# A change to a kernel

A Trainium2 kernel in raw Bass. Each change is traced through the code before it is run; then its result is given, and at the end why.

## The inputs

From the reference program:

~~~python
kernel_name = 'mk_prb_d1_jaxref_r8_756402'
_drawn_inputs = setup_inputs
def setup_inputs(seed: int=0):
    np.random.seed(seed)
    _w = jnp.asarray
    def _L0_attn_setup():
        import jax, jax.numpy as jnp
        import numpy as np
        HEADS = 16
        KV_HEADS = 8
        DIMS = 64
        IN_DIMS = 128
        B, S = (2, 256)
        def rope(x):
            seq_len, dim = (x.shape[-2], x.shape[-1])
            thetas = 1.0 / 1250 ** (jnp.arange(0, dim, 2) / dim)
            ang = jnp.arange(1, seq_len + 1)[:, None] * thetas[None, :]
            cos, sin = (jnp.cos(ang), jnp.sin(ang))
            xe, xo = (x[..., ::2], x[..., 1::2])
            real = xe * cos - xo * sin
            imag = xe * sin + xo * cos
            return jnp.stack([real, imag], axis=-1).reshape(x.shape)
        key = jax.random.key(seed)
        k1, k2, k3, k4, k5 = jax.random.split(key, 5)
        q = jax.random.normal(k1, (B, S, IN_DIMS), dtype=jnp.float32)
        sd = 1.0 / np.sqrt(IN_DIMS)
        Wq = jax.random.normal(k2, (IN_DIMS, HEADS * DIMS), dtype=jnp.float32) * sd
        Wk = jax.random.normal(k3, (IN_DIMS, KV_HEADS * DIMS), dtype=jnp.float32) * sd
        Wv = jax.random.normal(k4, (IN_DIMS, KV_HEADS * DIMS), dtype=jnp.float32) * sd
        Wo = jax.random.normal(k5, (HEADS * DIMS, IN_DIMS), dtype=jnp.float32) / np.sqrt(HEADS * DIMS)
        return {'q': q, 'Wq': Wq, 'Wk': Wk, 'Wv': Wv, 'Wo': Wo}
    _L0_attn_in = _L0_attn_setup()
    def _L0_ffn_setup():
        import jax, jax.numpy as jnp
        import numpy as np
        DIM = 128
        HIDDEN = 384
        SCALE = 1.0 / 127.0
        def _dequant(w_int, dtype):
            return w_int.astype(dtype) * jnp.asarray(SCALE, dtype)
        key = jax.random.key(seed)
        k_x, k_g, k_u, k_d = jax.random.split(key, 4)
        x = jax.random.normal(k_x, (4, 256, DIM), dtype=jnp.float32)
        w_gate = jax.random.randint(k_g, (HIDDEN, DIM), -127, 128, dtype=jnp.int32)
        w_up = jax.random.randint(k_u, (HIDDEN, DIM), -127, 128, dtype=jnp.int32)
        w_down = jax.random.randint(k_d, (DIM, HIDDEN), -127, 128, dtype=jnp.int32)
        return {'x': x, 'w_gate': w_gate, 'w_up': w_up, 'w_down': w_down}
    _L0_ffn_in = _L0_ffn_setup()
    _d = {'L0_attn_q': _L0_attn_in['q'], 'L0_attn_Wq': _L0_attn_in['Wq'], 'L0_attn_Wk': _L0_attn_in['Wk'], 'L0_attn_Wv': _L0_attn_in['Wv'], 'L0_attn_Wo': _L0_attn_in['Wo'], 'L0_ffn_w_gate': _L0_ffn_in['w_gate'], 'L0_ffn_w_up': _L0_ffn_in['w_up'], 'L0_ffn_w_down': _L0_ffn_in['w_down']}
    _x0 = _d['L0_attn_q']
    _d['L0_attn_q'] = jax.random.normal(jax.random.fold_in(jax.random.key(seed), 1), (4, 1024, 128), dtype=_x0.dtype)
    del _x0
    return _d
def setup_inputs(seed=0):
    import zlib
    import numpy as np
    out = dict(_drawn_inputs(seed))
    spreads = {}
    factors = {'L0_attn_Wq': 8.0, 'L0_attn_Wk': 8.0, 'L0_attn_Wv': 8.0, 'L0_attn_Wo': 8.0}
    for name, (base, spread) in spreads.items():
        noise = np.random.default_rng([zlib.crc32(name.encode()), seed]).standard_normal(out[name].shape)
        drawn = base * np.exp(spread * noise) if base else spread * noise
        out[name] = jnp.asarray(drawn.astype(out[name].dtype))
    for name, factor in factors.items():
        out[name] = (out[name] * factor).astype(out[name].dtype)
    return out
~~~

## The kernel

This version passes the check below. Parts that the changes do not touch are left out, as marked.

~~~python
import numpy as np
import concourse.bass as bass
from concourse import mybir
from contextlib import ExitStack
B, S, D = 4, 1024, 128
HEADS, DIMS = 16, 64
E = DIMS // 2
HG = 4
G = HEADS // HG
STEPS = B * G
UNITS = 2 * STEPS
HALF = S // 2
KT = S // 128
QT = HALF // 128
HID = 384
HT = HID // 128
NT = B * S // 128
SPLIT_K = 3 * E
SCORE_K = SPLIT_K + 2
RING = 4
EPS = 1e-5
TILES = HG * QT
PACKS = 2 * (3 * HG + 1)
UNITS_B = UNITS // B
CHUNKS = B * S // HALF
FF = CHUNKS * HT
SCALE = float(np.float32(1.0 / 127.0))
GROUPS = [slice(0, KT), slice(KT, NT)]
TILES_AT = {n: 1 for n in range(5, 5 + TILES)}
PROJECT_AT = {12: 2, 18: 3}
TRANSPOSE_AT = {HT * c - 2: c for c in range(2, CHUNKS)}
NE = HG
INVERT_AFTER = 9
def build(nc, x, tables, w_qkv, wo_even, wo_odd, w_gu, w_down, ident_in, out):
    F32, F32R, I32 = mybir.dt.float32, mybir.dt.float32r, mybir.dt.int32
    ALU, ACT, AX = mybir.AluOpType, mybir.ActivationFunctionType, mybir.AxisListType
    NW = w_qkv.shape[2]
    NB = NW // 128
    xT_dram = nc.dram_tensor("xT_scratch", (128, 2, B * S), F32, kind="Internal").ap()
    w_dram = nc.dram_tensor("w_scratch", (128, G, 2, NW), F32, kind="Internal").ap()
    y_dram = nc.dram_tensor("y_scratch", (128, NT, D), F32, kind="Internal").ap()
    ctx = ExitStack()
    with ctx:
        def keep(name, shape, dt=F32, scope=ctx):
            return scope.enter_context(nc.sbuf_tensor(name, shape, dt))
        def sem(name):
            return ctx.enter_context(nc.semaphore(name))
        ident = keep("ident", [128, 128])
        ones = keep("ones", [128, E])
# ... lines 50 to 57 left out
        wo_stage = [keep(f"wo_stage{n}", [128, D]) for n in range(2)]
# ... lines 59 to 61 left out
        o_raw = keep("o_raw", [128, HALF])
        den = keep("den", [128, HALF])
        den_inv = keep("den_inv", [128, QT, HG])
        y_part = keep("y_part", [128, HALF])
        o_norm = keep("o_norm", [128, HALF])
        y_acc = keep("y_acc", [128, KT, D])
        qk_pack = [None, None]
# ... lines 69 to 72 left out
        qk_pack[0] = keep("qk_pack0", [128, 2, 2, HG, HALF], F32R)
# ... lines 74 to 80 left out
        qk_pack[1] = keep("qk_pack1", [128, 2, 2, HG, HALF], F32R)
        with ExitStack() as early:
            xT_hl = keep("xT_hl", [128, 2, B * S], F32R, early)
        prob = keep("prob", [128, RING, HG, HALF])
        with ExitStack() as early:
            x_all = keep("x_all", [128, NT, D], F32, early)
        prob_sum = keep("prob_sum", [128, 2, HG, HALF])
# ... lines 88 to 96 left out
        bank_o = ctx.enter_context(nc.psum_tensor("bank_o", [128, 512], F32))
        bank_m = ctx.enter_context(nc.psum_tensor("bank_m", [128, 512], F32))
        bank_s = ctx.enter_context(nc.psum_tensor("bank_s", [128, 2, 512], F32))
        scores = ctx.enter_context(nc.psum_tensor("scores", [128, 4, 512], F32))
        where = [bank_o, bank_s[:, 0, :]] + (CHUNKS - 2) * [scores[:, 2, :]]
        x0_in, x_in, w_in, ffn_in, wo_loaded = sem("x0_in"), sem("x_in"), sem("w_in"), sem("ffn_in"), sem("wo_loaded")
        x0_saved = sem("x0_saved")
        w_saved, xT_saved, wg_in, xb_in, table_in = (sem("w_saved"), sem("xT_saved"), sem("wg_in"),
            sem("xb_in"), sem("table_in"))
        y_saved, y_in = [sem(f"y_saved{n}") for n in range(4)], sem("y_in")
        head_packed, v_packed = [sem(f"head_packed{h}") for h in range(HG)], sem("v_packed")
        packed, max_packed, wo_in, out_done = sem("packed"), sem("max_packed"), sem("wo_in"), sem("out_done")
        stats_done, aggr_done, var_done, sqrt_done = sem("stats_done"), sem("aggr_done"), sem("var_done"), sem("sqrt_done")
        newton, xn_done, xT_ready, xT_hi, xT_lo = sem("newton"), sem("xn_done"), sem("xT_ready"), sem("xT_hi"), sem("xT_lo")
        w_hi, w_lo, filled, gu_f, gu_hi, gu_lo, wo_done = (sem("w_hi"), sem("w_lo"), sem("filled"), sem("gu_f"),
                                                          sem("gu_hi"), sem("gu_lo"), sem("wo_done"))
        gate_ready, up_ready, silu_done, hid_done = sem("gate_ready"), sem("up_ready"), sem("silu_done"), sem("hid_done")
        down_ready, down_read, yf_done, rstd_done = sem("down_ready"), sem("down_read"), sem("yf_done"), sem("rstd_done")
        proj_ready, rope_read, rope_done, hi_done, lo_done, v_staged = (sem("proj_ready"), sem("rope_read"),
            sem("rope_done"), sem("hi_done"), sem("lo_done"), sem("v_staged"))
        max_ready, max_read, max_hi, max_lo, maxT_ready, maxT_read = (sem("max_ready"), sem("max_read"),
            sem("max_hi"), sem("max_lo"), sem("maxT_ready"), sem("maxT_read"))
        score_ready, prob_ready, pv_done, pair_done, sum_done, den_ready = (sem("score_ready"),
            sem("prob_ready"), sem("pv_done"), sem("pair_done"), sem("sum_done"), sem("den_ready"))
        o_read, den_read, denT_ready, inv_done, inv_spread, inv_ready = (sem("o_read"), sem("den_read"),
            sem("denT_ready"), sem("inv_done"), sem("inv_spread"), sem("inv_ready"))
        o_done, y_ready, y_read, y_added = sem("o_done"), sem("y_ready"), sem("y_read"), sem("y_added")
        block = ctx.enter_context(nc.Block())
        def at_least(eng, s, n):
            if isinstance(n, int) and n <= 0:
                return
            eng.wait_ge(s, n)
        def is_first(u):
            return isinstance(u, int) and u == 0
        def pairs_of_steps(body):
            for i in range(STEPS // 2):
                body(i, i == STEPS // 2 - 1)
        def is_second(u):
            return isinstance(u, int) and u <= 1
        def capped(n, most):
            return min(n, most) if isinstance(n, int) else n
        @block.sync
        def _(sp):
            sp.dma_start(x_all[:, 0:KT, :], x[0].rearrange("(n p) d -> p n d", p=128)).then_inc(x0_in, 16)
            sp.dma_start(ident[:], ident_in).then_inc(w_in, 16)
            sp.dma_start(w_raw[:].rearrange("p g c m -> p g (c m)"), w_qkv.rearrange("g p n -> p g n")).then_inc(w_in, 16)
            sp.dma_start(wgu_int[:], w_gu).then_inc(ffn_in, 16)
            sp.dma_start(wdn_int[:], w_down).then_inc(ffn_in, 16)
            sp.dma_start(table[:], tables[0]).then_inc(table_in, 16)
            for b in range(1, B):
                sp.dma_start(x_all[:, b * KT:(b + 1) * KT, :], x[b].rearrange("(n p) d -> p n d", p=128)).then_inc(x_in, 16)
            sp.dma_start(wo_e, wo_even).then_inc(wo_loaded, 16)
            sp.dma_start(wo_o, wo_odd).then_inc(wo_loaded, 16)
            def load_w(g):
                sp.dma_start(w_stage[:].bitcast(F32).rearrange("p a c m -> p a (c m)"),
                             w_dram[:, bass.ds(g, 1), :, :].rearrange("p g a n -> p (g a) n")).then_inc(wg_in, 16)
            def load_x(b):
                sp.dma_start(x_stage[:].bitcast(F32), xT_dram[:, :, bass.ds(b * S, S)]).then_inc(xb_in, 16)
            def load_tables(g):
                sp.dma_start(table[:].rearrange("p t c q -> p (t c q)"),
                             tables[bass.ds(g, 1)].rearrange("g p t c q -> p (g t c q)")).then_inc(table_in, 16)
            def pack_head(n, t, h, done):
                for r, parts in enumerate((slice(0, 3, 2), slice(0, 4, 3), slice(1, 3))):
                    sp.dma_start(qk_pack[n][r * E:(r + 1) * E, :, t, h, :].bitcast(F32),
                                 qk_stage[h * E:(h + 1) * E, parts, t, :].bitcast(F32)).then_inc(done, 16)
            def pack_heads(n, t):
                for h in range(HG):
                    pack_head(n, t, h, packed)
            def pack_v(n, t):
                sp.dma_start(v_sb[n][:, t * QT:(t + 1) * QT, :], v_stage[:, t * QT:(t + 1) * QT, :]).then_inc(packed, 16)
            def pack_max(v, n, t):
                sp.wait_ge(maxT_read, v + 1)
                sp.dma_start(qk_pack[n][SPLIT_K:SCORE_K, 0, t].bitcast(F32).rearrange("r h q -> r (h q)"),
                             max_rows[:]).then_inc(max_packed, 16)
            sp.wait_ge(lo_done, 4)
            sp.wait_ge(w_hi, G)
# ... lines 173 to 181 left out
            for t in range(2):
                sp.dma_start(v_sb[0][:, t * QT:(t + 1) * QT, :], v_stage[:, t * QT:(t + 1) * QT, :]).then_inc(v_packed, 16)
            sp.dma_start(w_dram, w_split[:].rearrange("p g a c m -> p g a (c m)").bitcast(F32)).then_inc(w_saved, 16)
            sp.wait_ge(xT_hi, 2)
            sp.wait_ge(xT_lo, 2)
            sp.dma_start(xT_dram[:, :, 0:S], xT_hl[:, :, 0:S].bitcast(F32)).then_inc(x0_saved, 16)
            for c in range(2, CHUNKS):
# ... lines 189 to 196 left out
                sp.wait_ge(yf_done, c - 1)
                sp.dma_start(y_dram[:, c * QT:(c + 1) * QT, :].rearrange("p n d -> p (n d)"), y_ffn[c % 4][:]).then_inc(y_saved[c % 4], 16)
            sp.wait_ge(w_saved, 16)
            sp.wait_ge(x0_saved, 16)
            sp.wait_ge(xT_saved, 16 * (B - 1))
            for n in range(4):
                sp.wait_ge(y_saved[n], 16 * len(range(n, CHUNKS, 4)) - (16 if n < 2 else 0))
            def store_out(b):
                sp.dma_start(out[bass.ds(b, 1)].rearrange("b (n p) d -> p (b n) d", p=128), y_acc[:]).then_inc(out_done, 16)
            def step(s, b, g, last_pair):
                n = g % 2
                nxt = g + 2
                new_x = not last_pair and (nxt % G == 0 or (isinstance(b, int) and (b, g) == (0, 0)))
                if not last_pair:
                    sp.wait_ge(proj_ready, 10 * s + 20)
                    if new_x:
                        load_x(b + 1 if nxt % G == 0 else b)
                if not (last_pair and n == 1):
                    at_least(sp, score_ready, 64 * s)
                    sp.wait_ge(lo_done, 4 * s + 6)
                    pack_heads(1 - n, 0)
                if not last_pair:
                    if new_x:
                        sp.wait_ge(xb_in, 16 * (b + (2 if nxt % G == 0 else 1)))
                    load_w(nxt % G)
                    sp.wait_ge(rope_done, 4 * s + 8)
                    load_tables(nxt % G)
                if not (last_pair and n == 1):
                    sp.wait_ge(v_staged, 2 * s + 3)
                    at_least(sp, pv_done, 16 * s)
                    pack_v(1 - n, 0)
                sp.dma_start(wo_stage[n][:], wo_sum[:, g, :]).then_inc(wo_in, 16)
                if not (last_pair and n == 1):
                    sp.wait_ge(lo_done, 4 * s + 8)
                    pack_heads(1 - n, 1)
                    sp.wait_ge(v_staged, 2 * s + 4)
                    pack_v(1 - n, 1)
                pack_max(2 * s + 1, n, 1)
                if g == 0 and not (isinstance(b, int) and b == 0):
                    sp.wait_ge(y_added, 2 * s)
                    store_out(b - 1)
                    sp.wait_ge(out_done, 16 * b)
                    sp.dma_start(y_acc[:], y_dram[:, bass.ds(b * KT, KT), :]).then_inc(y_in, 16)
                if not (last_pair and n == 1):
                    pack_max(2 * s + 2, 1 - n, 0)
            def batch(b, last):
                for g in range(G):
                    step(4 * b + g, b, g, last and g >= G - 2)
            for b in range(B):
                batch(b, b == B - 1)
            sp.wait_ge(y_added, UNITS)
            store_out(B - 1)
            sp.wait_ge(out_done, 16 * B)
        @block.tensor
        def _(pe):
            mm = nc.tensor.matmul
            def project(c, w, t, s, w_from=w_stage, x_from=x_stage):
                cols = slice(t * HALF, (t + 1) * HALF)
                if w_from is w_stage and c == 0:
                    pe.wait_ge(wg_in, 16 * (s - 1))
                if c % 2 == 0:
                    at_least(pe, rope_done, 2 * w + c // 2 - 1)
                else:
                    at_least(pe, rope_read, 4 * w + c - 3)
                for n, (a, r) in enumerate(((0, 0), (1, 0), (0, 1))):
                    last = mm(scores[:, c, :], w_from[:, a, c, :], x_from[:, r, cols], start=n == 0, stop=n == 2)
                last.then_inc(proj_ready, 1)
            def project_v(w, t, w_from=w_stage, x_from=x_stage, blocks=range(QT)):
                for j in blocks:
                    at = t * HALF + j * 128
                    for n, (a, r) in enumerate(((0, 0), (1, 0), (0, 1))):
                        last = mm(bank_m[:, j * 128:(j + 1) * 128], x_from[:, r, at:at + 128], w_from[:, a, 4, :],
                                  start=n == 0, stop=n == 2)
                if j == QT - 1:
                    last.then_inc(proj_ready, 1)
            def max_tile(v, m, n, t, places=2):
                at_least(pe, max_read, TILES * v + m + 1 - places)
                h = m // QT
                for c in range(2):
                    last = mm(scores[:, 2 * (m % places) + c, :], qk_pack[n][0:SPLIT_K, 0, t, h, (m % QT) * 128:(m % QT + 1) * 128],
                              qk_pack[n][0:SPLIT_K, 1, c, h, :], start=True, stop=True)
                last.then_inc(max_ready, 1)
            def transpose_max(v):
                pe.wait_ge(max_lo, v + 1)
                nc.tensor.transpose(bank_m[0:2 * TILES, 0:128], max_hl[:].rearrange("p a m -> p (a m)"), ident[:]).then_inc(maxT_ready, 1)
            def pv(u, kt, n):
                pe.wait_ge(prob_ready, NE * (KT * u + kt + 1))
                if kt == 0:
                    at_least(pe, o_read, u)
                for h in range(HG):
                    last = mm(bank_o[h * E:(h + 1) * E, :], v_sb[n][:, kt, h * E:(h + 1) * E], prob[:, kt % RING, h, :],
                              start=kt == 0, stop=kt == KT - 1)
                last.then_inc(pv_done, 1)
            def denominators(u, t):
                at_least(pe, y_read, u)
                pe.wait_ge(v_staged, capped(u + 5, UNITS))
                for h in range(HG):
                    mm(bank_m[h * E:(h + 1) * E, :], ones[:], prob[:, (KT - 1) % RING, h, :], start=True, stop=False)
                pe.wait_ge(sum_done, 5 * u + 5)
                for h in range(HG):
                    last = mm(bank_m[h * E:(h + 1) * E, :], ones[:], prob_sum[:, t, h, :], start=False, stop=True)
                last.then_inc(den_ready, 1)
            def transpose_den(u):
                pe.wait_ge(den_read, u + 1)
                for j in range(QT):
                    last = nc.tensor.transpose(bank_m[:, j * 128:(j + 1) * 128], den[:, j * 128:(j + 1) * 128], ident[:])
                last.then_inc(denT_ready, 1)
            def transpose_inv(u):
                pe.wait_ge(inv_spread, u + 1)
                for j in range(QT):
                    last = nc.tensor.transpose(bank_m[:, j * 128:(j + 1) * 128], den[:, j * 128:(j + 1) * 128], ident[:])
                last.then_inc(inv_ready, 1)
            def project_out(u, n, s):
                pe.wait_ge(o_done, u + 1)
                pe.wait_ge(wo_in, 16 * (s + 1))
                pe.wait_ge(v_staged, capped(u + 6, UNITS))
                for j in range(QT):
                    last = mm(bank_m[:, j * D:(j + 1) * D], o_norm[:, j * 128:(j + 1) * 128], wo_stage[n][:], start=True, stop=True)
                last.then_inc(y_ready, 1)
            def transpose_x(n):
                pe.wait_ge(xn_done, 4 * n + 4)
                if n > 2:
                    pe.wait_ge(xT_hi, n)
                    pe.wait_ge(xT_lo, n)
                for k in range(4):
                    last = nc.tensor.transpose(where[n][:, k * 128:(k + 1) * 128], xn[n][:, k, :], ident[:])
                last.then_inc(xT_ready, 1)
            def project_early(w):
                for c in range(4):
                    project(c, w, w % 2, w // 2, w_split[:, w // 2], xT_hl)
            def project_v_early(w):
                at_least(pe, v_staged, w)
                project_v(w, w % 2, w_split[:, w // 2], xT_hl)
# ... lines 330 to 345 left out
            def down(n):
                pe.wait_ge(hid_done, n + 1)
                if n % HT == 0:
                    at_least(pe, down_read, n // HT)
                for j in range(QT):
                    last = mm(down_bank[:, j * D:(j + 1) * D], hidden[:, n % HT, j * 128:(j + 1) * 128], wdn[:, n % HT, :],
                              start=n % HT == 0 and j == 0, stop=n % HT == HT - 1 and j == QT - 1)
                last.then_inc(down_ready, 1)
# ... lines 354 to 395 left out
            def slot(i, j, t, last_pair):
# ... lines 397 to 401 left out
                def score(kt, h):
                    at_least(pe, prob_ready, NE * (KT * u + kt) + h - 1)
                    mm(bank_s[:, h % 2, :],
                       qk_pack[j][0:SCORE_K, 1, kt // QT, h, (kt % QT) * 128:(kt % QT + 1) * 128],
                       qk_pack[j][0:SCORE_K, 0, t, h, :], start=True, stop=True).then_inc(score_ready, 1)
                def pv_pair(kt):
                    if kt > 0:
                        pv(u, kt - 2, j)
                        pv(u, kt - 1, j)
                    elif not is_first(u):
                        pv(u - 1, KT - 2, j if t == 1 else 1 - j)
                        pv(u - 1, KT - 1, j if t == 1 else 1 - j)
                def maxima():
                    if do_max:
                        m = next(tiles)
                        if m < 2:
                            pe.wait_ge(rope_done, capped(2 * u + 7 + m, 2 * UNITS))
                        max_tile(v, m, v_n, v_t)
                def project_chunk(c):
                    if not last_pair:
                        pe.wait_ge(max_read, TILES * v + TILES - 1 + c // 2)
                        project(c, w, t, s + 2)
                pe.wait_ge(max_packed, 16 * u + 16)
                if isinstance(u, int) and u == 2:
                    pe.wait_ge(filled, 3)
# ... lines 427 to 484 left out
                        project_chunk(0)
                        score(kt, 2)
                        if do_max:
                            at_least(pe, o_done, u)
                            transpose_max(v)
                        project_chunk(1)
                        score(kt, 3)
                        project_chunk(2)
                    else:
                        project_chunk(3)
                        score(kt, 1)
                        if not last_pair:
                            pe.wait_ge(maxT_read, v + 1)
                            project_v(w, t, blocks=range(QT // 2))
                        score(kt, 2)
                        if not last_pair:
                            project_v(w, t, blocks=range(QT // 2, QT))
                        score(kt, 3)
            def body(i, last_pair):
                for j in range(2):
                    for t in range(2):
                        slot(i, j, t, last_pair)
            pairs_of_steps(body)
            pv(UNITS - 1, KT - 2, 1)
            pv(UNITS - 1, KT - 1, 1)
            project_out(UNITS - 2, 1, STEPS - 1)
            denominators(UNITS - 1, 1)
            transpose_den(UNITS - 1)
            transpose_inv(UNITS - 1)
            project_out(UNITS - 1, 1, STEPS - 1)
        @block.scalar
        def _(act):
            A = nc.scalar.activation
            def stage_free(s):
                if isinstance(s, int) and s == 1:
                    for h in range(HG):
                        act.wait_ge(head_packed[h], 96)
                    act.wait_ge(v_packed, 32)
                else:
                    at_least(act, packed, 16 * PACKS * (s - 1))
            def round_hi(c, w, t, s):
                act.wait_ge(rope_done, 2 * w + c + 1)
                stage_free(s)
                nc.scalar.copy(qk_stage[:, 2 * c, t, :], rope[:, 2 * c, :]).then_inc(hi_done, 1)
            def stage_v(w, t, s):
                act.wait_ge(proj_ready, 5 * w + 5)
                stage_free(s)
                nc.scalar.copy(v_stage[:, t * QT:(t + 1) * QT, :].rearrange("p n d -> p (n d)"), bank_m[:]).then_inc(v_staged, 1)
            def read_maxT(v):
                act.wait_ge(maxT_ready, v + 1)
                at_least(act, max_packed, 16 * v)
                nc.scalar.copy(max_rows[:], bank_m[0:2 * TILES, 0:128]).then_inc(maxT_read, 1)
            def root(k):
                act.wait_ge(var_done, k + 1)
                A(rstd[:, 1, GROUPS[k]], rstd[:, 0, GROUPS[k]], ACT.Sqrt).then_inc(sqrt_done, 1)
            def round_w(g):
                nc.scalar.copy(w_split[:, g, 0], w_raw[:, g]).then_inc(w_hi, 1)
            def round_x(n):
                act.wait_ge(xT_ready, n + 1)
                nc.scalar.copy(xT_hl[:, 0, n * 512:(n + 1) * 512], where[n][:, :]).then_inc(xT_hi, 1)
# ... lines 545 to 559 left out
            def read_down(c):
                act.wait_ge(down_ready, HT * (c + 1))
                if c < 2:
                    act.wait_ge(gu_lo, 1)
                    to = y_acc[:, c * QT:(c + 1) * QT, :].rearrange("p n d -> p (n d)")
                else:
                    act.wait_ge(wo_done, 1)
                    if c >= 6:
                        act.wait_ge(y_saved[c % 4], 16)
                    to = y_ffn[c % 4][:]
                nc.scalar.copy(to, scores[:, 3, :]).then_inc(down_read, 1)
            for n in range(FF):
                act.wait_ge(gate_ready, n + 1)
# ... lines 573 to 585 left out
            read_down(CHUNKS - 1)
            def read_o(u):
                act.wait_ge(pv_done, 8 * u + 8)
                at_least(act, o_done, u)
                nc.scalar.copy(o_raw[:], bank_o[:]).then_inc(o_read, 1)
            def read_den(u):
                act.wait_ge(den_ready, u + 1)
                at_least(act, inv_ready, u)
                nc.scalar.copy(den[:], bank_m[:]).then_inc(den_read, 1)
            def spread_inv(u):
                act.wait_ge(inv_done, u + 1)
                nc.scalar.copy(den[:].rearrange("p (j h e) -> p j h e", j=QT, h=HG),
                               den_inv[:].unsqueeze(3).to_broadcast([128, QT, HG, E])).then_inc(inv_spread, 1)
            def read_y(u):
                act.wait_ge(y_ready, u + 1)
                at_least(act, y_added, u)
                nc.scalar.copy(y_part[:], bank_m[:]).then_inc(y_read, 1)
            def slot(i, j, t, last_pair):
                u, s = 4 * i + 2 * j + t, 2 * i + j
                first = is_first(u)
                staged = not (last_pair and (j, t) != (0, 0))
                for kt in range(KT):
                    if not (first and kt < RING):
                        act.wait_ge(pv_done, 8 * u + kt - 3)
                        if kt < 2:
                            act.wait_ge(pair_done, u)
                        elif kt == 2:
                            act.wait_ge(sum_done, 5 * u)
                        elif kt == 3:
                            act.wait_ge(den_ready, u)
                        elif kt < 6:
                            act.wait_ge(sum_done, 5 * u + 1)
                        else:
                            act.wait_ge(sum_done, 5 * u + kt - 4)
                    for h in range(HG):
                        act.wait_ge(score_ready, 32 * u + 4 * kt + h + 1)
                        A(prob[:, kt % RING, h, :], bank_s[:, h % 2, :], ACT.Exp).then_inc(prob_ready, 1)
                        if (kt, h) == (0, 2) and not first and staged:
                            stage_v(u + 3, 1 - t, s + 1 + t)
                        elif (kt, h) == (0, 3) and not first:
                            read_o(u - 1)
                        elif (kt, h) == (1, 1) and staged:
                            round_hi(0, u + 3, 1 - t, s + 1 + t)
                        elif (kt, h) == (1, 3) and not is_second(u):
                            read_y(u - 2)
                        elif (kt, h) == (2, 1):
                            if staged:
                                round_hi(1, u + 3, 1 - t, s + 1 + t)
                            if not first:
                                read_den(u - 1)
                        elif (kt, h) == (4, 1) and not first:
                            spread_inv(u - 1)
                        elif (kt, h) == (6, 2) and not (last_pair and j == 1 and t == 1):
                            read_maxT(u + 1)
            def body(i, last_pair):
                for j in range(2):
                    for t in range(2):
                        slot(i, j, t, last_pair)
            act.wait_ge(x0_saved, 16)
            act.wait_ge(xT_saved, 16 * (B - 1))
            pairs_of_steps(body)
            read_o(UNITS - 1)
            read_y(UNITS - 2)
            read_den(UNITS - 1)
            spread_inv(UNITS - 1)
            read_y(UNITS - 1)
        @block.vector
        def _(dve):
            V = nc.vector
            def rotate(w, t, s):
                at_least(dve, lo_done, 2 * w)
                dve.wait_ge(table_in, 16 * (s + 1))
                for k in range(2):
                    dve.wait_ge(proj_ready, 5 * w + 2 * k + 1)
                    V.tensor_tensor(scores[:, 2 * k, :], scores[:, 2 * k, :], table[:, t, 2 * k, :], ALU.mult).then_inc(rope_read, 1)
                    dve.wait_ge(proj_ready, 5 * w + 2 * k + 2)
                    V.tensor_tensor(rope[:, 2 * k + 1, :], scores[:, 2 * k + 1, :], table[:, t, 2 * k + 1, :], ALU.mult).then_inc(rope_read, 1)
                    dve.wait_ge(rope_read, 4 * w + 2 * k + 2)
                    V.tensor_tensor(rope[:, 2 * k, :], scores[:, 2 * k, :], rope[:, 2 * k + 1, :], ALU.add).then_inc(rope_done, 1)
            def reduce_tile(v, m, places=2):
                dve.wait_ge(max_ready, TILES * v + m + 1)
                at = 2 * (m % places)
                V.tensor_reduce(row_max[:, m:m + 1], scores[:, at:at + 2, :].rearrange("p c k -> p (c k)"),
                                axis=AX.X, op=ALU.max).then_inc(max_read, 1)
            def split_max(v):
                dve.wait_ge(max_read, TILES * v + TILES)
                at_least(dve, maxT_ready, v)
                V.tensor_copy(max_hl[:, 0, :].bitcast(F32R), row_max[:]).then_inc(max_hi, 1)
                dve.wait_ge(max_hi, v + 1)
                V.tensor_tensor(max_hl[:, 1, :], row_max[:], max_hl[:, 0, :], ALU.subtract).then_inc(max_lo, 1)
            V.memset(ones[:], 1.0).then_inc(filled, 1)
            def statistics(k):
                tiles = GROUPS[k]
                for n in range(tiles.start, tiles.stop):
                    V.bn_stats(stats[:, n, :], x_all[:, n, :]).then_inc(stats_done, 1)
                for n in range(tiles.start, tiles.stop):
                    dve.wait_ge(stats_done, n + 1)
                    V.bn_aggr(mean_var[:, n, :], stats[:, n, :]).then_inc(aggr_done, 1)
                dve.wait_ge(aggr_done, tiles.stop)
                V.tensor_scalar(rstd[:, 0, tiles], mean_var[:, tiles, 1], EPS, None, ALU.add).then_inc(var_done, 1)
                dve.wait_ge(sqrt_done, k + 1)
                V.reciprocal(rstd[:, 2, tiles], rstd[:, 1, tiles]).then_inc(newton, 1)
                dve.wait_ge(newton, 4 * k + 1)
                V.tensor_tensor(rstd[:, 3, tiles], rstd[:, 2, tiles], rstd[:, 2, tiles], ALU.mult).then_inc(newton, 1)
                dve.wait_ge(newton, 4 * k + 2)
                V.tensor_tensor(rstd[:, 1, tiles], rstd[:, 3, tiles], rstd[:, 0, tiles], ALU.mult).then_inc(newton, 1)
                dve.wait_ge(newton, 4 * k + 3)
                V.tensor_scalar(rstd[:, 3, tiles], rstd[:, 1, tiles], -0.5, 1.5, ALU.mult, ALU.add).then_inc(newton, 1)
                dve.wait_ge(newton, 4 * k + 4)
                V.tensor_tensor(rstd[:, 1, tiles], rstd[:, 2, tiles], rstd[:, 3, tiles], ALU.mult).then_inc(rstd_done, 1)
            def normalise_x(c):
                dve.wait_ge(rstd_done, min(c // 2, 1) + 1)
                if c >= 4:
                    dve.wait_ge(xT_ready, c - 1)
                for k in range(QT):
                    at = c * QT + k
                    V.tensor_scalar(xn[c][:, k, :], x_all[:, at, :], mean_var[:, at, 0:1], rstd[:, 1, at:at + 1],
                                    ALU.subtract, ALU.mult).then_inc(xn_done, 1)
            def low_w(g):
                dve.wait_ge(w_hi, g + 1)
                V.tensor_tensor(w_split[:, g, 1], w_raw[:, g], w_split[:, g, 0].bitcast(F32), ALU.subtract).then_inc(w_lo, 1)
            def low_x(n):
                dve.wait_ge(xT_hi, n + 1)
                V.tensor_tensor(xT_hl[:, 1, n * 512:(n + 1) * 512], where[n][:, :],
                                xT_hl[:, 0, n * 512:(n + 1) * 512].bitcast(F32), ALU.subtract).then_inc(xT_lo, 1)
# ... lines 711 to 717 left out
            dve.wait_ge(ffn_in, 32)
            V.tensor_scalar(wgu_f, wgu_int[:], SCALE, None, ALU.mult).then_inc(gu_f, 1)
            V.tensor_scalar(wdn[:], wdn_int[:], SCALE, None, ALU.mult).then_inc(gu_f, 1)
            dve.wait_ge(gu_hi, 1)
            V.tensor_tensor(wgu[:, 1], wgu_f, wgu[:, 0].bitcast(F32), ALU.subtract).then_inc(gu_lo, 1)
# ... lines 723 to 727 left out
            for n in range(FF):
                dve.wait_ge(silu_done, n + 1)
                dve.wait_ge(up_ready, n + 1)
                at_least(dve, down_ready, n + 1 - HT)
                V.tensor_tensor(hidden[:, n % HT, :], silu[:, n % 2, :], up_bank[n % 2][:, :], ALU.mult).then_inc(hid_done, 1)
                if n == 1:
                    rotate(1, 1, 0)
# ... lines 735 to 745 left out
            def pair_sum(u):
                dve.wait_ge(prob_ready, NE * (KT * u + 6))
                at_least(dve, sum_done, 5 * u - 1)
                V.tensor_tensor(prob_pair[:], prob[:, 4 % RING], prob[:, 5 % RING], ALU.add).then_inc(pair_done, 1)
            def invert(u):
                dve.wait_ge(denT_ready, u + 1)
                V.reciprocal(den_inv[:], bank_m[:].rearrange("p (j h e) -> p j h e", j=QT, h=HG)[:, :, :, 0]).then_inc(inv_done, 1)
            def normalise(u):
                dve.wait_ge(inv_ready, u + 1)
                dve.wait_ge(o_read, u + 1)
                at_least(dve, y_ready, u)
                V.tensor_tensor(o_norm[:], o_raw[:], bank_m[:], ALU.mult).then_inc(o_done, 1)
            def slot(i, j, t, last_pair):
                u = 4 * i + 2 * j + t
                do_max = not (last_pair and j == 1 and t == 1)
                if do_max:
                    for m in range(TILES):
                        reduce_tile(u + 1, m)
                        if m == INVERT_AFTER and not is_first(u):
                            invert(u - 1)
                    split_max(u + 1)
                else:
                    invert(u - 1)
                if not is_first(u):
                    normalise(u - 1)
                pair_sum(u)
                if not last_pair:
                    rotate(u + 4, t, 2 * i + j + 2)
            def body(i, last_pair):
                for j in range(2):
                    for t in range(2):
                        slot(i, j, t, last_pair)
            pairs_of_steps(body)
            invert(UNITS - 1)
            normalise(UNITS - 1)
        @block.gpsimd
        def _(pool):
            TT = nc.gpsimd.tensor_tensor
            def split_lo(w, t):
                for k in range(2):
                    pool.wait_ge(hi_done, 2 * w + k + 1)
                    TT(qk_stage[:, 2 * k + 1, t, :], rope[:, 2 * k, :], qk_stage[:, 2 * k, t, :].bitcast(F32), ALU.subtract).then_inc(lo_done, 1)
            for g in range(1, G):
                pool.wait_ge(w_hi, g + 1)
                pool.wait_ge(w_lo, g)
                TT(w_split[:, g, 1], w_raw[:, g], w_split[:, g, 0].bitcast(F32), ALU.subtract).then_inc(w_lo, 1)
            split_lo(0, 0)
            pool.wait_ge(wo_loaded, 32)
            TT(wo_sum[:], wo_e, wo_o, ALU.add).then_inc(wo_done, 1)
            split_lo(1, 1)
            pool.wait_ge(w_hi, G)
            pool.wait_ge(w_lo, G)
            pool.wait_ge(gu_f, 2)
            pool.wait_ge(lo_done, 4)
            nc.gpsimd.memset(qk_pack[0][SPLIT_K:SCORE_K, 1].bitcast(F32), -1.0).then_inc(filled, 1)
            pool.wait_ge(filled, 2)
            def add_x(c):
                pool.wait_ge(down_read, c + 1)
                to = y_acc[:, c * QT:(c + 1) * QT, :].rearrange("p n d -> p (n d)") if c < 2 else y_ffn[c % 4][:]
                done = TT(to, to, x_all[:, c * QT:(c + 1) * QT, :].rearrange("p n d -> p (n d)"), ALU.add)
                if c < 2:
                    done.then_inc(y_in, 8)
                else:
                    done.then_inc(yf_done, 1)
# ... lines 810 to 816 left out
            pool.wait_ge(yf_done, CHUNKS - 2)
            nc.gpsimd.memset(qk_pack[1][SPLIT_K:SCORE_K, 1].bitcast(F32), -1.0).then_inc(filled, 1)
            pool.wait_ge(filled, 3)
            def add_probs(u, t):
                at_least(pool, den_ready, u - 1)
                pool.wait_ge(prob_ready, NE * (KT * u + 2))
                TT(prob_sum[:, t], prob[:, 0], prob[:, 1], ALU.add).then_inc(sum_done, 1)
                for n, kt in enumerate((2, 3, 4, 6)):
                    if kt == 4:
                        pool.wait_ge(pair_done, u + 1)
                    else:
                        pool.wait_ge(prob_ready, NE * (KT * u + kt + 1))
                    pool.wait_ge(sum_done, 5 * u + n + 1)
                    part = prob_pair[:] if kt == 4 else prob[:, kt % RING]
                    TT(prob_sum[:, t], prob_sum[:, t], part, ALU.add).then_inc(sum_done, 1)
            def add_out(u, t, b):
                pool.wait_ge(y_read, u + 1)
                pool.wait_ge(y_in, 16 * b + 16)
                at_least(pool, y_added, u)
                y = y_acc[:, t * QT:(t + 1) * QT, :].rearrange("p n d -> p (n d)")
                TT(y, y_part[:], y, ALU.add).then_inc(y_added, 1)
            def slot(i, j, t, last_pair):
                u = 4 * i + 2 * j + t
                if not (last_pair and (j, t) != (0, 0)):
                    split_lo(u + 3, 1 - t)
                if not is_second(u):
                    add_out(u - 2, t, (u - 2) // UNITS_B)
                add_probs(u, t)
            def body(i, last_pair):
                for j in range(2):
                    for t in range(2):
                        slot(i, j, t, last_pair)
            pairs_of_steps(body)
            add_out(UNITS - 2, 0, B - 1)
            add_out(UNITS - 1, 1, B - 1)
_INPUTS = ["x", "tables", "w_qkv", "wo_even", "wo_odd", "w_gu", "w_down", "ident_in"]
def _tables():
    f = np.float32
    def angles(dim):
        e = np.arange(0, dim, 2).astype(f) / f(dim)
        theta = f(1.0) / (np.float64(1250.0) ** e.astype(np.float64)).astype(f)
        a = (np.arange(1, S + 1).astype(f)[None, :] * theta[:, None]).astype(np.float64)
        return np.cos(a).astype(f), np.sin(a).astype(f)
    qc, qs = angles(HEADS * DIMS)
    kc, ks = angles(HEADS * E)
    p = _order().reshape(G, 128)
    half = f(0.5)
    sign = np.where(p % 2 == 0, f(-1), f(1))[:, :, None]
    t = np.stack([(qc + qs)[p] * half, (qc - qs)[p] * half, kc[p // 2], ks[p // 2] * sign], axis=2)
    t = t.reshape(G, 128, 4, 2, HALF).transpose(0, 1, 3, 2, 4)
    return np.ascontiguousarray(t.astype(f))
def _order():
    return (np.arange(HEADS)[:, None] * E + np.concatenate([np.arange(0, E, 2), np.arange(1, E, 2)])[None, :]).reshape(-1)
def kernel(**inputs):
    import concourse.bacc as bacc
    from concourse.bass_utils import run_bass_kernel_spmd
# ... lines 873 to 876 left out
    cols = [wq[:, 2 * p], wq[:, 2 * p + 1], wk[:, p], wk[:, swapped], wv]
# ... lines 878 to 891 left out
    args = [nc.dram_tensor(n, arrays[n].shape, mybir.dt.from_np(arrays[n].dtype), kind="ExternalInput").ap() for n in _INPUTS]
    out = nc.dram_tensor("out", (B, S, D), mybir.dt.float32, kind="ExternalOutput").ap()
# ... lines 894 to 897 left out
~~~

## The check

Each version is built for the chip and then run in the instruction-level simulator with its race detector on. The run must end, and the outputs must be finite and agree with the reference within bounds. A version can fail by a data race, a semaphore race, a deadlock, NaN or inf, wrong values, a read of memory that it has not written, or a refusal by the build. The simulator fills memory that was never written with NaN and refuses most reads of bytes that still belong to an earlier tile.

## Change 1, to the kernel above

~~~diff
--- before.py
+++ after.py
@@ -121,11 +121,15 @@
         o_read, den_read, denT_ready, inv_done, inv_spread, inv_ready = (sem("o_read"), sem("den_read"),
             sem("denT_ready"), sem("inv_done"), sem("inv_spread"), sem("inv_ready"))
         o_done, y_ready, y_read, y_added = sem("o_done"), sem("y_ready"), sem("y_read"), sem("y_added")
+        inv_block, o_block, y_block, out_block = sem("inv_block"), sem("o_block"), sem("y_block"), sem("out_block")
         block = ctx.enter_context(nc.Block())
         def at_least(eng, s, n):
             if isinstance(n, int) and n <= 0:
                 return
             eng.wait_ge(s, n)
+        LAST = UNITS - 1
+        places = [bank_s[:, 0, :], bank_s[:, 1, :]] + [scores[:, c, :] for c in range(4)]
+        y_last = scores[:, 0, :]
         def is_first(u):
             return isinstance(u, int) and u == 0
         def pairs_of_steps(body):
@@ -244,9 +248,14 @@
                     step(4 * b + g, b, g, last and g >= G - 2)
             for b in range(B):
                 batch(b, b == B - 1)
-            sp.wait_ge(y_added, UNITS)
-            store_out(B - 1)
-            sp.wait_ge(out_done, 16 * B)
+            def store_tiles(tiles):
+                sp.dma_start(out[B - 1].rearrange("(n p) d -> p n d", p=128)[:, tiles, :], y_acc[:, tiles, :]).then_inc(out_done, 16)
+            sp.wait_ge(y_added, LAST)
+            store_tiles(slice(0, QT))
+            for j in range(0, QT, 2):
+                sp.wait_ge(out_block, j + 2)
+                store_tiles(slice(QT + j, QT + j + 2))
+            sp.wait_ge(out_done, 16 * (B - 1) + 16 * 3)
         @block.tensor
         def _(pe):
             mm = nc.tensor.matmul
@@ -503,15 +512,64 @@
             def body(i, last_pair):
                 for j in range(2):
                     for t in range(2):
-                        slot(i, j, t, last_pair)
+                        if 4 * i + 2 * j + t < LAST:
+                            slot(i, j, t, last_pair)
+            def last_score(k):
+                if k < 2:
+                    pe.wait_ge(prob_ready, NE * KT * LAST + k - 1)
+                elif k < len(places):
+                    pe.wait_ge(max_read, TILES * UNITS)
+                else:
+                    pe.wait_ge(prob_ready, NE * KT * LAST + k - len(places) + 1)
+                kt, h = k // HG, k % HG
+                mm(places[k % len(places)],
+                   qk_pack[1][0:SCORE_K, 1, kt // QT, h, (kt % QT) * 128:(kt % QT + 1) * 128],
+                   qk_pack[1][0:SCORE_K, 0, 1, h, :], start=True, stop=True).then_inc(score_ready, 1)
+            def last_slot():
+                pe.wait_ge(max_packed, 16 * LAST + 16)
+                for kt in range(KT):
+                    last_score(HG * kt)
+                    last_score(HG * kt + 1)
+                    if kt == 1:
+                        pv(LAST - 1, KT - 2, 1)
+                        pv(LAST - 1, KT - 1, 1)
+                    elif kt % 2 == 1:
+                        pv(LAST, kt - 3, 1)
+                        pv(LAST, kt - 2, 1)
+                    last_score(HG * kt + 2)
+                    last_score(HG * kt + 3)
+                    if kt == 1:
+                        project_out(LAST - 2, 0, STEPS - 2)
+                    elif kt == 2:
+                        denominators(LAST - 1, 0)
+                    elif kt == 3:
+                        transpose_den(LAST - 1)
+                    elif kt == 5:
+                        transpose_inv(LAST - 1)
+            def last_denominators():
+                pe.wait_ge(y_read, LAST)
+                for n, part in enumerate((prob[:, (KT - 2) % RING], prob_sum[:, 1], prob[:, (KT - 1) % RING])):
+                    if n == 0:
+                        pe.wait_ge(prob_ready, NE * (KT * LAST + KT - 1))
+                    elif n == 1:
+                        pe.wait_ge(sum_done, 5 * LAST + 5)
+                    else:
+                        pe.wait_ge(prob_ready, NE * KT * UNITS)
+                    for h in range(HG):
+                        last = mm(bank_m[h * E:(h + 1) * E, :], ones[:], part[:, h, :], start=n == 0, stop=n == 2)
+                last.then_inc(den_ready, 1)
+            def last_out(j):
+                pe.wait_ge(o_block, j + 1)
+                mm(y_last[:, j * D:(j + 1) * D], o_norm[:, j * 128:(j + 1) * 128], wo_stage[1][:],
+                   start=True, stop=True).then_inc(y_block, 1)
             pairs_of_steps(body)
-            pv(UNITS - 1, KT - 2, 1)
-            pv(UNITS - 1, KT - 1, 1)
-            project_out(UNITS - 2, 1, STEPS - 1)
-            denominators(UNITS - 1, 1)
-            transpose_den(UNITS - 1)
-            transpose_inv(UNITS - 1)
-            project_out(UNITS - 1, 1, STEPS - 1)
+            last_slot()
+            project_out(LAST - 1, 1, STEPS - 1)
+            pv(LAST, KT - 2, 1)
+            last_denominators()
+            pv(LAST, KT - 1, 1)
+            for j in range(QT):
+                last_out(j)
         @block.scalar
         def _(act):
             A = nc.scalar.activation
@@ -640,15 +698,39 @@
             def body(i, last_pair):
                 for j in range(2):
                     for t in range(2):
-                        slot(i, j, t, last_pair)
+                        if 4 * i + 2 * j + t < LAST:
+                            slot(i, j, t, last_pair)
             act.wait_ge(x0_saved, 16)
             act.wait_ge(xT_saved, 16 * (B - 1))
+            def last_slot():
+                for kt in range(KT):
+                    act.wait_ge(pv_done, 8 * LAST + kt - 3)
+                    if kt < 2:
+                        act.wait_ge(pair_done, LAST)
+                    elif kt == 2:
+                        act.wait_ge(sum_done, 5 * LAST)
+                    elif kt == 3:
+                        act.wait_ge(den_ready, LAST)
+                    elif kt < 6:
+                        act.wait_ge(sum_done, 5 * LAST + 1)
+                    else:
+                        act.wait_ge(sum_done, 5 * LAST + kt - 4)
+                    for h in range(HG):
+                        k = HG * kt + h
+                        act.wait_ge(score_ready, NE * KT * LAST + k + 1)
+                        A(prob[:, kt % RING, h, :], places[k % len(places)], ACT.Exp).then_inc(prob_ready, 1)
+                        if (kt, h) == (2, 0):
+                            read_o(LAST - 1)
+                        elif (kt, h) == (2, 2):
+                            read_y(LAST - 2)
+                        elif (kt, h) == (3, 2):
+                            read_den(LAST - 1)
+                        elif (kt, h) == (4, 3):
+                            spread_inv(LAST - 1)
             pairs_of_steps(body)
-            read_o(UNITS - 1)
-            read_y(UNITS - 2)
-            read_den(UNITS - 1)
-            spread_inv(UNITS - 1)
-            read_y(UNITS - 1)
+            last_slot()
+            read_y(LAST - 1)
+            read_o(LAST)
         @block.vector
         def _(dve):
             V = nc.vector
@@ -774,10 +856,45 @@
             def body(i, last_pair):
                 for j in range(2):
                     for t in range(2):
-                        slot(i, j, t, last_pair)
+                        if 4 * i + 2 * j + t < LAST:
+                            slot(i, j, t, last_pair)
+            def last_sum(n, kt):
+                dve.wait_ge(prob_ready, NE * (KT * LAST + kt + 1))
+                if n == 0:
+                    V.tensor_tensor(prob_sum[:, 1], prob[:, 0], prob[:, 1], ALU.add).then_inc(sum_done, 1)
+                else:
+                    dve.wait_ge(sum_done, 5 * LAST + n)
+                    V.tensor_tensor(prob_sum[:, 1], prob_sum[:, 1], prob[:, kt % RING], ALU.add).then_inc(sum_done, 1)
+            def last_slot():
+                dve.wait_ge(den_ready, LAST - 1)
+                for n, kt in enumerate(range(1, KT - 2)):
+                    last_sum(n, kt)
+                    if kt == 3:
+                        invert(LAST - 1)
+                    elif kt == KT - 3:
+                        normalise(LAST - 1)
+            def last_block(j):
+                cols = slice(j * 128, (j + 1) * 128)
+                if j == 0:
+                    dve.wait_ge(den_ready, UNITS)
+                V.reciprocal(den[:, cols], bank_m[:, cols]).then_inc(inv_block, 1)
+                dve.wait_ge(inv_block, j + 1)
+                if j == 0:
+                    dve.wait_ge(o_read, UNITS)
+                    dve.wait_ge(y_ready, LAST)
+                V.tensor_tensor(o_norm[:, cols], o_raw[:, cols], den[:, cols], ALU.mult).then_inc(o_block, 1)
+            def last_add(j):
+                dve.wait_ge(y_block, j + 1)
+                y = y_acc[:, QT + j, :]
+                V.tensor_tensor(y, y_last[:, j * D:(j + 1) * D], y, ALU.add).then_inc(out_block, 1)
             pairs_of_steps(body)
-            invert(UNITS - 1)
-            normalise(UNITS - 1)
+            last_slot()
+            dve.wait_ge(y_added, LAST - 1)
+            for j in range(QT):
+                last_block(j)
+                if j > 0:
+                    last_add(j - 1)
+            last_add(QT - 1)
         @block.gpsimd
         def _(pool):
             TT = nc.gpsimd.tensor_tensor
@@ -845,10 +962,11 @@
             def body(i, last_pair):
                 for j in range(2):
                     for t in range(2):
-                        slot(i, j, t, last_pair)
+                        if 4 * i + 2 * j + t < LAST:
+                            slot(i, j, t, last_pair)
             pairs_of_steps(body)
-            add_out(UNITS - 2, 0, B - 1)
-            add_out(UNITS - 1, 1, B - 1)
+            add_out(LAST - 2, 1, B - 1)
+            add_out(LAST - 1, 0, B - 1)
 _INPUTS = ["x", "tables", "w_qkv", "wo_even", "wo_odd", "w_gu", "w_down", "ident_in"]
 def _tables():
     f = np.float32
~~~

### Trace

1. The diff, in order.
 - New semaphores `inv_block`, `o_block`, `y_block`, `out_block`; `LAST` = 31; `places` = both halves of `bank_s` plus the four `scores` banks; `y_last` = `scores[:, 0, :]`.
 - Sync: the final store becomes three stores on `out_done`.
 - Tensor: unit 31 gets `last_slot`, `last_denominators`, `last_out`.
 - Scalar: unit 31 gets its own slot, then `read_y(30)` and `read_o(31)`.
 - Vector: `last_sum` now writes `prob_sum[:, 1]` and increments `sum_done`; `last_block` and `last_add` are new.
 - GpSimd: stops after slot 30, then `add_out(29)` and `add_out(30)`.

2. Sync. The stores for batches 0 to 2 give `out_done` = 48; the three new ones bring 96, and the last wait is 48 + 48 = 96. The first store waits `y_added` 31, which `add_out(0..30)` delivers. The later ones wait `out_block` 2 and 4, from four `last_add` calls. They cover tiles 4-5 and 6-7. Counts and ranges agree.

3. The rotation of score banks. Is a bank overwritten before its Exp? Score k = 6 goes to place 0 and waits `prob_ready` 992 + 1, so the Exp of k = 0 is complete. For k = 31 the wait is 992 + 26, which covers k = 25, the previous user of place 1. For k = 2..5 the wait is `max_read` 512 = 16 * 32, so every maximum of unit 31 has been read. For k = 0, 1 the waits are 991 and 992, against the last Exp uses of `bank_s` by unit 30. Each bank has its reader closed.

4. Can the tail lock up? At kt = 1 the tensor queue issues `pv(30, 6)` and `pv(30, 7)`, giving `pv_done` 248, which Scalar needs for `read_o(30)` at (2, 0). `project_out(29)` follows; `read_y(29)` at (2, 2) gives `y_read` 30, which `denominators(30)` needs at kt = 2. Its `den_ready` 31 opens Scalar's kt = 3. At kt = 3 the tensor queue runs `pv(31, 0)` and `pv(31, 1)`, opening Scalar's kt = 4 and 5 (249, 250). At kt = 5 come `pv(31, 2)` and `(31, 3)`, for 251 and 252. After the slot, `project_out(30)` takes `o_done` 31 from `normalise(30)`; `read_y(30)` waits `y_added` 30, which `add_out(29)` supplies. No cycle appears.

5. The final blocks. `last_block` writes `den` after `normalise(30)` has waited `inv_ready` 31, so the transposes out of `den` are complete. It reads `bank_m` after `den_ready` 32. `o_norm` is rewritten only after `y_ready` 31. `last_out` writes `scores[:, 0, :]` after `o_block`, which lies behind all of unit 31's `prob_ready`; k = 26 was that bank's last score. `last_add` has one PSUM input and follows `y_added` 30, so `add_out(29)` on the second half of `y_acc` is complete. `add_out(30)` touches the first half only. Operands are legal.

6. `sum_done` now has two incrementing engines. GpSimd supplies five per unit for units 0..30, ending at 5 * 31 = 155. Vector then supplies 156..160 through `last_sum`. Is Vector's first increment ordered after GpSimd's last?
 Vector's guard on that first call is:
 - `dve.wait_ge(den_ready, LAST - 1)`, that is 30, the denominators of unit 29, which needed only `sum_done` 150;
 - `dve.wait_ge(prob_ready, NE * (KT * LAST + kt + 1))` with kt = 1, that is 4 * 250 = 1000.
 For n = 0 there is no wait on `sum_done`.

7. What does `prob_ready` 1000 imply about GpSimd? It means Scalar has finished kt = 0 and 1 of unit 31. Those iterations wait `pair_done` 31 and `pv_done` 245 and 246. The wait `sum_done` 5 * 31 = 155 comes only at kt = 2. In unit 30, kt = 7 waited `sum_done` 5 * 30 + 3 = 153. So Scalar certifies 153, and `pair_done` 31 certifies only Vector's own `pair_sum(30)`.
 GpSimd's last two additions of unit 30, over `prob_pair` and over `prob[:, 2]`, remain possibly pending; they bring 154 and 155.

8. Could another route close it? On Vector, `pair_sum(30)` waits `sum_done` 5 * 30 - 1 = 149. On the tensor engine, `denominators(30)` is the one with `sum_done` 155, and it is issued at kt = 2, after score k = 11; neither Vector's `den_ready` 30 nor scores k = 0..7 depend on it. `pack_max(31)` depends on `maxT_read` 32, issued by Scalar in unit 30 at kt = 6, behind only 152. After `add_probs(30)`, GpSimd's next outward signal is `y_added` 30, which lies behind `read_y(29)` at (2, 2). Some lines of the tensor engine's `slot` are left out, but GpSimd's two final additions are visible elsewhere only through `sum_done` or that later `y_added`.

9. The consequence by numbers. With GpSimd at 154 and Vector's first sum finishing, `sum_done` reads 155. Scalar's `act.wait_ge(sum_done, 5 * LAST)` passes, and so may `denominators(30)`, while GpSimd is still adding `prob[:, 2]` into `prob_sum[:, 0]`. Those waits can be met by either engine's increment. If met early, Scalar's write of `prob` slot 2 and the tensor read of `prob_sum[:, 0]` would also lose their guards. The Trainium skill says engines run in parallel and synchronize only through semaphores, so no queue order joins Vector to GpSimd.

10. `prob_sum` itself. Vector writes half 1; unit 29's reader of that half is closed by `den_ready` 30, and GpSimd's unit 30 uses half 0. That data access is sound; the counter is the fault.

11. Weighing. Stores, bank rotation, tail blocks and progress close. The shared `sum_done` does not: Vector's increment to the counter is unordered with GpSimd's 154 and 155, while waits for 155 are outstanding. A race detector that follows ordering should name this on any schedule; the follow-on data race depends on timing. The forecast is a semaphore race.

Verdict before the run: it fails with a semaphore race (chance of passing: 6 in 100).

### Result

The version failed with a semaphore race.

~~~text
SemaphoreRace: DVE (I-13953) increments semaphore 165:sum_done from 155 to 156 and is not ordered after Pool (I-14742)'s wait for it >= 154, which can be met by Pool (I-14739) (incremented it to 154) and also by this update: on hardware the wait may pass after either.
~~~

## Trying a fix

Steps 6 and 7 found this: DVE's increment of `sum_done` to 156 is `last_sum(0, 1)`; Pool's wait for 154 is `add_probs(30)` at kt = 6. Vector needs one wait for 155, `5 * LAST`, before its first sum; no other counter changes engine.

~~~diff
--- before.py
+++ after.py
@@ -868,4 +868,5 @@
             def last_slot():
                 dve.wait_ge(den_ready, LAST - 1)
+                dve.wait_ge(sum_done, 5 * LAST)
                 for n, kt in enumerate(range(1, KT - 2)):
                     last_sum(n, kt)
~~~

All of GpSimd's 155 increments now precede Vector's first, so every wait up to 155 has its counted increments ordered before 156. GpSimd's last sums need `pair_done` 31, which Vector gave in `pair_sum(30)`, so no cycle forms. The remaining risk is a second fault: `last_out(j + 1)` may write the `scores` bank while `last_add(j)` reads other columns of it, a bank collision that a check by bytes would pass. Chance of passing: 85 in 100.

The patched version failed with a data race.

~~~text
PsumBankConflict: PSUM bank conflict (core 0): PE WRITE(scores) and the earlier DVE READ(scores) both use PSUM bank 4, partitions 0-31, and nothing orders them: the earlier instruction is DVE instruction #1016 and engine PE is only synchronized with DVE instructions through #1015. Two engines may not access one 2048-byte PSUM bank within the same 32-partition quadrant at the same time, reads included and whether or not their bytes overlap (here partitions 0-127 on DVE and 0-127 on PE): the bank is one single-ported RAM per partition and the hardware does not arbitrate. On trn2 the NEFF runs to completion and NRT reports TRAINIUM_NC_ERROR_TYPE_PSUM_COLLISION (NRT_EXEC_COMPLETED_WITH_ERR, code 1004), a colliding read can return corrupted data and a colliding Activation or DVE write is mostly dropped; measured for every pairing of a PE write, an Activation read or write and a DVE read or write in one block, clean across quadrants and across banks. Order the two with a semaphore wait, or put them on different banks. (neuron-cc's scheduler fences such pairs, in a pass concourse does not r
~~~

### A second try, on top of the first

The `sum_done` fault is gone, and a fault that it hid now shows. The message, cut at its end, has PE writing `scores` while DVE instruction #1016 reads bank 4, PE being ordered only after #1015. With `y_last = scores[:, 0, :]`, all four blocks share one bank. Vector issues `last_block(1)`, which gives `o_block` 2, then `last_add(0)`. `last_out(1)` waits only for `o_block` 2, so it may write columns 128 to 255 while `last_add(0)` reads columns 0 to 127. Blocks 2 and 3 repeat this. Different columns do not help, since the conflict is by bank. A wait on `out_block` or separate banks would repair it. Four `scores` banks are free behind `prob_ready` 1024, so one per block removes the sharing and keeps the blocks pipelined.

~~~diff
--- before.py
+++ after.py
@@ -130,5 +130,5 @@
         LAST = UNITS - 1
         places = [bank_s[:, 0, :], bank_s[:, 1, :]] + [scores[:, c, :] for c in range(4)]
-        y_last = scores[:, 0, :]
+        y_last = scores
         def is_first(u):
             return isinstance(u, int) and u == 0
@@ -561,5 +561,5 @@
             def last_out(j):
                 pe.wait_ge(o_block, j + 1)
-                mm(y_last[:, j * D:(j + 1) * D], o_norm[:, j * 128:(j + 1) * 128], wo_stage[1][:],
+                mm(y_last[:, j, 0:D], o_norm[:, j * 128:(j + 1) * 128], wo_stage[1][:],
                    start=True, stop=True).then_inc(y_block, 1)
             pairs_of_steps(body)
@@ -888,5 +888,5 @@
                 dve.wait_ge(y_block, j + 1)
                 y = y_acc[:, QT + j, :]
-                V.tensor_tensor(y, y_last[:, j * D:(j + 1) * D], y, ALU.add).then_inc(out_block, 1)
+                V.tensor_tensor(y, y_last[:, j, 0:D], y, ALU.add).then_inc(out_block, 1)
             pairs_of_steps(body)
             last_slot()
~~~

Each `last_out(j)` now writes bank j of `scores` and only `last_add(j)` reads it, after `y_block` j + 1. `last_denominators` has waited for `prob_ready` 1024, so every Exp on those four banks is complete before the first write. `QT` is 4, which matches the bank count, and no PSUM is added. The new risk is small: shapes stay 128 by 128. Another tail fault may still lie behind this one, though the counts and buffers recounted show none. Chance of passing: 90 in 100.

The patched version passed the check.

The race detector reports nothing, and the simulator's values agree; the patched version was not run on a chip. It cures both faults. The wait for 155 is not the sole remedy that "Vector needs" suggests: a counter of Vector's own would do. It gives up the overlap of Vector's first tail sum with GpSimd's last two additions of unit 30. The separate banks keep the pipelining; no try tested them alone.

## Why change 1 failed

A wait that two unordered updates can meet is a race, as the first message states. In the original kernel Pool alone incremented `sum_done`. The second rule is the Trainium skill's PSUM page: accesses of two engines to one bank and quadrant must be ordered, whatever the columns. Originally one `project_out` filled `bank_m` before `read_y` read it. On a chip, Scalar could overwrite `prob` slot 2 while Pool adds it; not run.

The trace in hindsight. The forecast was right. Steps 6 and 7 decided it, and they hold. Step 9 followed the waits for 155; the message names Pool's own wait, a neighbour with the same cause.

Step 11 is false in "tail blocks and progress close" as to the tail blocks, as the second run showed. Step 5 tested the bank of `y_last` against its last score only, and not one block's product against the previous block's read.

Step 8 admits left-out lines of `slot`; the first message settles that no path there orders the two. The patched version passed with the order added and with one bank per block.

To carry over. When a change hands part of a counter's increments to another engine, check that the new engine's first increment is ordered after every earlier wait on that counter, or after the increments which that wait counted, the old engine's own waits included. When it cuts a PSUM result into pipelined blocks, check each block's write against the reads of the earlier blocks by bank and 32-partition quadrant, not by column.
